# A change to a kernel

A Trainium2 kernel in raw Bass. Each change is traced through the code before it is run; then its result is given, and at the end why.

## The inputs

From the reference program:

~~~python
kernel_name = 'mk_lm_tower_d1_tok_ids2048_r4_ed7b90'
~~~

The reference program's inputs, by name, type and shape:

~~~text
x: int32 [2, 1024]
L0_tok_emb: float32 [12500, 75]
L0_tok_W: float32 [75, 512]
L0_tok_b: float32 [512]
L0_attn_W_qkv: float32 [1536, 512]
L0_attn_b_qkv: float32 [1536]
L0_attn_W_out: float32 [512, 512]
L0_attn_b_out: float32 [512]
L0_ffn_W1: float32 [7, 512, 512]
L0_ffn_Wg: float32 [7, 512, 512]
L0_ffn_W2: float32 [7, 512, 512]
L0_ffn_Ws1: float32 [512, 512]
L0_ffn_Wsg: float32 [512, 512]
L0_ffn_Ws2: float32 [512, 512]
L0_ffn_gate_w: float32 [512, 7]
L0_ffn_gate_b: float32 [7]
L0_ffn_biases: float32 [7]
~~~

## The kernel

This version passes the check below. Parts that the changes do not touch are left out, as marked.

~~~python
from contextlib import ExitStack
import concourse.bass as bass
from concourse import mybir
ALU = mybir.AluOpType
ACT = mybir.ActivationFunctionType
AXX = mybir.AxisListType.X
F32 = mybir.dt.float32
F32R = mybir.dt.float32r
BF16 = mybir.dt.bfloat16
I32 = mybir.dt.int32
P = 128
BATCH, SEQ = 2, 1024
TOKENS = BATCH * SEQ
TILES = TOKENS // P
TPB = SEQ // P
D = 512
DC = D // P
EMB = 75
HEADS, DK = 16, 32
# ... lines 20 to 23 left out
EXPERTS, TOPK = 7, 3
HID = 512
SLOTS = TOKENS * TOPK // P + EXPERTS - 1
LN_EPS = 1e-5
SCALE = float(DK) ** -0.5
NEG = -1.0e30
HF = DK // 2
QB = 512
class Chain:
    def __init__(self, eng, sem, per_iter, base):
        self.eng, self.sem, self.per_iter, self.base, self.n = eng, sem, per_iter, base, 0
    def inc(self, ins):
        self.n += 1
        return ins.then_inc(self.sem, 1)
    def wait(self):
# ... lines 39 to 71 stand in the diff
        last = pe.matmul(out, l, r, start=(i == 0), stop=(i == len(terms) - 1))
    return last
def phase_a(nc, t, keep):
    qk, v_all, ident, cs = (keep["q"], keep["k"]), keep["v"], keep["ident"], keep["cs"]
    with ExitStack() as ctx:
        sb = lambda n, s, d: ctx.enter_context(nc.sbuf_tensor("a_" + n, s, d))
        sem = lambda n: ctx.enter_context(nc.semaphore("a_" + n))
        ps = [ctx.enter_context(nc.psum_tensor(f"a_ps{i}", [P, 512], F32)) for i in range(8)]
        wh = sb("wh", [P, DC, 3 * D], F32R)
# ... lines 81 to 91 stand in the diff
        rows = sb("rows", [P, 2, EMB + 1], F32)
        rth = sb("rth", [EMB + 1, P], F32R)
        rtl = sb("rtl", [EMB + 1, P], F32R)
        h = sb("h", [P, 2, D], F32)
# ... lines 96 to 100 left out
        xn = sb("xn", [P, D], F32)
        xh = sb("xh", [P, 2, D], F32R)
        xl = sb("xl", [P, 2, D], F32R)
        qb = sb("qb", [P, 2, D], F32)
        ra = sb("ra", [P, 2, D], F32)
        rb = sb("rb", [P, 2, D], F32)
# ... lines 107 to 112 stand in the diff
        rth_ok = sem("rth_ok")
        rtl_ok = sem("rtl_ok")
        h_ps = sem("h_ps")
        h_ok = sem("h_ok")
# ... lines 117 to 134 left out
            for n in range(TILES - PEEL, TILES):
                body(n, n % 2, TILES - n)
        def uses(n, u):
            return (n - u) // 2 + 1
# ... lines 139 to 146 stand in the diff
                    sp.wait_ge(h_ok, n + 1)
                    sp.dma_start(t["h0"][bass.ds(n * P, P), :], h[:, u, :]).then_inc(h_out[u], 16)
# ... lines 149 to 154 stand in the diff
                    pool.tensor_copy(row_ids[:, u, :], ids[:, bass.ds(n, 1)]).then_inc(ids_ok, 1)
                    pool.wait_ge(ids_ok, n + 1)
                    pool.nop().then_inc(held, 1)
                    pool.indirect_dma_start(out=rows[:, u, 0:EMB], out_offset=None, in_=t["emb"],
                                            in_offset=bass.IndirectOffsetOnAxis(ap=row_ids[:, u, :], axis=0)
                                            ).then_inc(gathered[u], 16)
# ... lines 161 to 172 stand in the diff
                gather(2, 0)
                root(0)
                def body(n, u, left):
                    if left > 3:
                        pool.wait_ge(rows_t, n + 2)
                        gather(n + 3, 1 - u)
                    if left > 1:
                        root(n + 1)
                    for j in range(2):
                        pool.wait_ge(turned, n * 4 + 2 * j + 2)
                        pool.tensor_tensor(qk[j][:, bass.ds(n, 1), :].rearrange("p a d -> p (a d)"),
                                           ra[:, j, :], rb[:, j, :], ALU.add).then_inc(roped, 1)
                steps(pool, body)
                pool.wait_ge(roped, 2 * TILES + 2)
            @block.tensor
            def _(pe):
                def turn_rows(n, u):
                    pe.wait_ge(gathered[u], uses(n, u) * 16)
                    pe.transpose(ps[0][0:EMB + 1, 0:P], rows[:, u, :], ident[:, :]).then_inc(rows_t, 1)
                def embed(n, u):
                    pe.wait_ge(rtl_ok, n + 1)
                    products(pe, ps[1][:, :], [(rth[:, :], th[:, :]), (rth[:, :], tl[:, :]), (rtl[:, :], th[:, :])]
                             ).then_inc(h_ps, 1)
                def turn_x(n):
                    pe.wait_ge(xn_ok, n + 1)
                    for c in range(DC):
                        mm = pe.transpose(ps[2][:, c * P:(c + 1) * P], xn[:, c * P:(c + 1) * P], ident[:, :])
                    mm.then_inc(xt_ps, 1)
                def project(n, u, j):
# ... lines 202 to 211 stand in the diff
                        embed(n + 1, 1 - u)
                    if left > 2:
                        turn_rows(n + 2, u)
                    pe.wait_ge(xl_ok, n + 1)
                    pe.wait_ge(biased, n * 2 + 1)
                    project(n, u, 0)
                    if left > 1:
                        turn_x(n + 1)
                    pe.wait_ge(biased, n * 2 + 2)
                    project(n, u, 1)
                    pe.wait_ge(v_ok, n + 1)
                    project(n, u, 2)
                steps(pe, body)
            @block.scalar
            def _(act):
                def rows_high(n):
                    act.wait_ge(rows_t, n + 1)
                    act.activation(rth[:, :], ps[0][0:EMB + 1, 0:P], ACT.Copy).then_inc(rth_ok, 1)
                def scale_h(n, u):
                    act.wait_ge(h_ps, n + 1)
                    act.wait_ge(h_out[u], uses(n, u) * 16)
                    act.activation(h[:, u, :], ps[1][:, :], ACT.Copy, scale=float(D) ** 0.5).then_inc(h_ok, 1)
# ... lines 234 to 242 stand in the diff
                        scale_h(n + 1, 1 - u)
                    if left > 2:
                        rows_high(n + 2)
                    if left > 1:
                        x_high(n + 1, 1 - u)
                steps(act, body)
            @block.vector
            def _(dve):
                def rows_low(n):
                    dve.wait_ge(rth_ok, n + 1)
                    dve.tensor_tensor(rtl[:, :], ps[0][0:EMB + 1, 0:P], rth[:, :].bitcast(F32), ALU.subtract
                                      ).then_inc(rtl_ok, 1)
                def normalise(n, u):
# ... lines 256 to 265 left out
                    dve.tensor_scalar(xn[:, :], h[:, u, :], mv[:, 0:1], rstd[:, 0:1], ALU.subtract, ALU.mult
                                      ).then_inc(xn_ok, 1)
                def x_low(n, u):
                    dve.wait_ge(xh_ok, n + 1)
                    dve.tensor_tensor(xl[:, u, :], ps[2][:, :], xh[:, u, :].bitcast(F32), ALU.subtract
                                      ).then_inc(xl_ok, 1)
                def rotate(n, j):
# ... lines 273 to 277 left out
                    src = qb[:, j, :].rearrange("p (a d) -> p a d", a=HEADS)
                    cos = cs[:, 0, bass.ds(n * DK, DK)]
                    dve.tensor_tensor(ra[:, j, :].rearrange("p (a d) -> p a d", a=HEADS), src,
                                      cos.unsqueeze(1).broadcast_to([P, HEADS, DK]), ALU.mult).then_inc(turned, 1)
                    dst = rb[:, j, :].rearrange("p (a d) -> p a d", a=HEADS)
                    for k in range(2):
                        sin = cs[:, 1, bass.ds(n * DK + k * HF, HF)]
                        ins = dve.tensor_tensor(dst[:, :, k * HF:(k + 1) * HF], src[:, :, (1 - k) * HF:(2 - k) * HF],
                                                sin.unsqueeze(1).broadcast_to([P, HEADS, HF]), ALU.mult)
# ... lines 287 to 297 stand in the diff
                        normalise(n + 1, 1 - u)
                    if left > 2:
                        rows_low(n + 2)
                    rotate(n, 0)
# ... lines 302 to 305 left out
                    dve.tensor_tensor(v_all[:, bass.ds(n, 1), :].rearrange("p a d -> p (a d)"),
# ... lines 307 to 309 left out
def phase_b(nc, t, keep):
    qk, v_all, ident, identb = (keep["q"], keep["k"]), keep["v"], keep["ident"], keep["identb"]
    with ExitStack() as ctx:
        sb = lambda n, s, d: ctx.enter_context(nc.sbuf_tensor("b_" + n, s, d))
        sem = lambda n: ctx.enter_context(nc.semaphore("b_" + n))
        bank = lambda n: ctx.enter_context(nc.psum_tensor("b_" + n, [P, QB], F32))
# ... lines 316 to 323 left out
        vu = sb("vu", [P, BATCH, TPB, P], F32)
        ones = sb("ones", [P, DK], F32)
        SPB = QB // P
        mx = sb("mx", [P, HPG, TPB], F32)
        mx2 = sb("mx2", [P, 2, HPG, TPB - SPB], F32)
        mxt = sb("mxt", [HPG * TPB, P], F32R)
# ... lines 330 to 334 left out
        high = sem("high")
        low = sem("low")
# ... lines 337 to 345 left out
        st = sem("st")
# ... lines 347 to 356 left out
        RECS = 8
        pieces = [(qt, h, s) for qt in range(TPB) for h in range(HPG) for s in range(0, (qt + 1) * P, QB)]
        NM = len(pieces)
        def offset(i):
# ... lines 361 to 370 stand in the diff
            return out + [(0.3, ("combine", 0)), (1.5, ("maxima", 0))]
        def attend(with_next, with_split):
            FROM, TO = 0.08, 0.93
            ready = prepare() if with_next else []
            total = sum(c for c, _ in ready)
            work = sum(QB - offset(i) for i in range(NB))
            plan, done, at, parts = [], 0.0, 0.0, []
            for i in range(NB):
                for h in range(HPG):
                    plan.append(("score_t", i * HPG + h))
                    at += (QB - offset(i)) / HPG / work
                    while ready and done + ready[0][0] <= total * (at - FROM) / (TO - FROM) + 1e-6:
                        c, s = ready.pop(0)
                        done += c
                        plan.append(s)
                    if h == 1 and i > 0:
                        plan.append(("weigh", i - 1))
                    elif h == HPG - 1 and i > 0:
                        plan.append(("sum", i - 1))
                        if blocks[i][1] == 0:
                            parts = [("norm", (blocks[i - 1][0], r)) for r in range(RECS)]
                    elif parts:
                        plan.append(parts.pop(0))
# ... lines 394 to 399 left out
        for _, (kind, what) in prepare():
            if kind == "combine":
                continue
            users += [("turn", 2 * what), ("turn", 2 * what + 1)] if kind == "turn" else [(kind, what)]
        def ring_bank(user):
            return ring[users.index(user) % RING]
        def units(eng, begin, step):
# ... lines 407 to 415 left out
            for _, (kind, what) in prepare():
# ... lines 417 to 424 left out
        def chunk(j, b, g, k):
            a = qk[j][:, b * TPB + k, bass.ds(g * P, P)]
            return a.rearrange("p (h d) -> p h d", h=HPG)
        assert BATCH == 2
        with nc.Block() as block:
            @block.sync
            def _(sp):
                def step(kind, what, n, b, g):
                    if kind == "maxima":
                        sp.wait_ge(mxt_ok, n + 2)
                        sp.dma_start(q3t[KS:KS + 1, b, :, :].rearrange("o h (k q) -> o (h k) q", q=P).bitcast(F32),
                                     mxt[:, :].bitcast(F32)).then_inc(row_in, 16)
                sp.dma_start(keep["out_w"][:, :, :], t["out_w"].rearrange("(c p) n -> p c n", p=P)
                             ).then_inc(keep["out_w_in"], 16)
                units(sp, None, step)
                sp.wait_ge(row_in, 16 * UNITS)
                sp.wait_ge(keep["out_w_in"], 16)
            @block.gpsimd
            def _(pool):
                pool.memset(ones[:, :], 1.0).then_inc(set_, 1)
                pool.wait_ge(set_, 1)
                pool.nop().then_inc(norm, 1)
                def values(n, b, g):
                    if not (isinstance(n, int) and n == 0):
                        pool.wait_ge(pv, n * NB)
                    pool.tensor_copy(vu[:, b, :, :], v_all[:, b * TPB:(b + 1) * TPB, bass.ds(g * P, P)]).then_inc(v_in, 1)
                def step(kind, what, n, b, g):
                    if kind == "norm" and what[1] == RECS - 1:
                        Q = what[0]
                        pool.wait_ge(rec_ok, (n * NQ + Q + 2) * RECS)
                        pool.wait_ge(pv_out, n * NQ + Q + 2)
                        pool.tensor_tensor(qk[0][:, b * TPB + Q * SPB:b * TPB + (Q + 1) * SPB, bass.ds(g * P, P)],
                                           pvs[:, :].rearrange("p (a q) -> p a q", q=P),
                                           rec[:, :].rearrange("p (a q) -> p a q", q=P), ALU.mult).then_inc(norm, 1)
                    elif kind == "split" and what == 0 and isinstance(n, int) and n == 0:
                        pool.wait_ge(v_in, 1)
                        pool.memset(k3t[KS:KS + 1, :, :, :].bitcast(F32), 1.0).then_inc(set_, 1)
                        pool.wait_ge(set_, 2)
                units(pool, values, step)
                pool.wait_ge(norm, UNITS * NQ + 1)
            @block.tensor
            def _(pe):
                pe.nop().then_inc(turned, 4)
                pe.nop().then_inc(pv, NB)
                def free(n, user):
# ... lines 470 to 472 left out
                    done_, per = {"turn": (t_in, 2 * TPB), "score": (mx_ok, NM), "maxima": (mxt_ok, 1)}[kind]
                    pe.wait_ge(done_, n * per + per * own + i + 1)
                def turn(n, b, k):
                    for j, src in enumerate((q3, k3)):
                        user = ("turn", 2 * k + j)
                        pe.wait_ge(low, n * 2 * TPB + 2 * k + j + 1)
                        free(n, user)
                        for h in range(HPG):
                            mm = pe.transpose(ring_bank(user)[0:KS, h * P:(h + 1) * P],
                                              src[:, k % 2, h, :].bitcast(F32), ident[:, :])
                        mm.then_inc(turned, 1)
                def score(n, b, p):
                    qt, h, s = pieces[p]
                    out = ring_bank(("score", p))
                    if h == 0 and s == 0:
                        pe.wait_ge(t_in, n * 2 * TPB + 2 * TPB + 2 * qt + 2)
                    free(n, ("score", p))
                    w = min(QB, (qt + 1) * P - s)
                    diag = s + w == (qt + 1) * P
                    mm = pe.matmul(out[:, 0:w], q3t[0:KS, b, h, qt * P:(qt + 1) * P], k3t[0:KS, b, h, s:s + w],
                                   start=True, stop=not diag)
                    if diag:
                        mm = pe.matmul(out[:, w - P:w], identb[:, :], keep["mask_q"][:, :], start=False, stop=True)
                    mm.then_inc(smax, 1)
                def maxima(n, b):
                    pe.wait_ge(mx_all, n + 1)
                    free(n, ("maxima", 0))
                    pe.transpose(ring_bank(("maxima", 0))[0:HPG * TPB, 0:P], mx[:, :, :].rearrange("p h k -> p (h k)"),
                                 ident[:, :]).then_inc(mxt_ps, 1)
                def score_t(n, b, j):
# ... lines 503 to 511 left out
                    if diag:
                        mm = pe.matmul(sc_t[j % ST][:, 0:P], identb[:, :], keep["mask_k"][:, :], start=False, stop=True)
                    mm.then_inc(st, 1)
# ... lines 515 to 542 left out
            def _(act):
                act.nop().then_inc(t_in, 2 * TPB)
# ... lines 545 to 547 left out
                def highs(n, b, g, k):
                    act.wait_ge(turned, n * 2 * TPB + 2 * k + 2)
                    for j, (dst, at) in enumerate(((q3, slice(0, 2 * DK)), (k3, slice(0, KS)))):
                        out = dst[:, k % 2, :, at].rearrange("p h (r d) -> p h r d", d=DK)
                        out = out if j == 0 else out[:, :, 0:3:2, :]
                        act.activation(out, chunk(j, b, g, k).unsqueeze(2).broadcast_to([P, HPG, 2, DK]), ACT.Copy
                                       ).then_inc(high, 1)
                def step(kind, what, n, b, g):
                    if kind == "turn":
                        k = what
                        for j, dst in enumerate((q3t, k3t)):
                            act.wait_ge(turned, n * 2 * TPB + 2 * k + j + 1 + 4)
                            act.activation(dst[0:KS, b, :, k * P:(k + 1) * P], ring_bank(("turn", 2 * k + j))[0:KS, :]
                                           .rearrange("p (h q) -> p h q", h=HPG), ACT.Copy).then_inc(t_in, 1)
# ... lines 562 to 566 left out
                    elif kind == "maxima":
                        act.wait_ge(mxt_ps, n + 1)
                        act.activation(mxt[:, :], ring_bank(("maxima", 0))[0:HPG * TPB, 0:P], ACT.Copy, scale=-1.0).then_inc(mxt_ok, 1)
                    elif kind == "score_t":
                        j = what
                        w = QB - offset(j // HPG)
                        act.wait_ge(st, n * NH + j + 1)
# ... lines 574 to 577 left out
                    elif kind == "sum" and (what == NB - 1 or blocks[what + 1][1] == 0):
# ... lines 579 to 581 left out
                        act.activation(pvs[:, :], acc[0][:, :], ACT.Copy).then_inc(pv_out, 1)
                units(act, None, step)
            @block.vector
            def _(dve):
# ... lines 586 to 588 left out
                def lows(n, b, g, k):
                    for j, (dst, hi, lo) in enumerate(((q3, 0, 2), (k3, 0, 1))):
                        dve.wait_ge(high, n * 2 * TPB + 2 * k + j + 1)
                        dve.tensor_tensor(dst[:, k % 2, :, lo * DK:(lo + 1) * DK], chunk(j, b, g, k),
                                          dst[:, k % 2, :, hi * DK:(hi + 1) * DK].bitcast(F32), ALU.subtract
                                          ).then_inc(low, 1)
                def step(kind, what, n, b, g):
# ... lines 596 to 600 left out
                    elif kind == "score":
                        qt, h, s = pieces[what]
# ... lines 603 to 624 left out
MATS = 3
class Weights:
    def __init__(self, nc, ctx, t):
        self.t = t
        self.W = ctx.enter_context(nc.sbuf_tensor("W", [P, 2, MATS, 2, DC, HID], F32R))
        self.stage = ctx.enter_context(nc.sbuf_tensor("stage", [P, MATS, DC * HID], F32))
        self.landed = [ctx.enter_context(nc.semaphore(f"w_landed{m}")) for m in range(MATS)]
        self.w_hi = ctx.enter_context(nc.semaphore("w_hi"))
        self.w_lo = ctx.enter_context(nc.semaphore("w_lo"))
# ... lines 634 to 637 left out
    def load(self, sp, l, expert=None):
        if not (isinstance(l, int) and l == 0):
            sp.wait_ge(self.w_lo, l * MATS)
        for m in range(MATS):
            src = self.t[("ws1", "wsg", "ws2")[m]] if expert is None else \
                self.t[("w1", "wg", "w2")[m]][bass.ds(expert, 1), :, :, :].rearrange("a p c n -> p (a c) n")
            sp.dma_start(self.stage[:, m, :].rearrange("p (c n) -> p c n", c=DC), src).then_inc(self.landed[m], 16)
    def split_high(self, act, l, m):
        act.wait_ge(self.landed[m], l * 16 + 16)
        act.activation(self.part(l, m, 0), self.stage[:, m, :], ACT.Copy).then_inc(self.w_hi, 1)
    def split_low(self, dve, l, m):
        dve.wait_ge(self.w_hi, l * MATS + m + 1)
        dve.tensor_tensor(self.part(l, m, 1), self.stage[:, m, :], self.part(l, m, 0).bitcast(F32),
                          ALU.subtract).then_inc(self.w_lo, 1)
    def wait(self, pe, l, m):
        pe.wait_ge(self.w_lo, l * MATS + m + 1)
def phase_c(nc, t, keep, logits, weights):
    heads, ident = keep["q"], keep["ident"]
    with ExitStack() as ctx:
        sb = lambda n, s, d: ctx.enter_context(nc.sbuf_tensor("c_" + n, s, d))
        sem = lambda n: ctx.enter_context(nc.semaphore("c_" + n))
        pair = lambda n: [ctx.enter_context(nc.psum_tensor(f"c_{n}{u}", [P, D], F32)) for u in range(2)]
        ps_o, ps_x, ps_g = pair("ps_o"), pair("ps_x"), pair("ps_g")
        wh = sb("wh", [P, DC, D], F32R)
        wl = sb("wl", [P, DC, D], F32R)
# ... lines 663 to 670 left out
        xn = sb("xn", [P, 2, D], F32)
# ... lines 672 to 679 left out
        const_in = sem("const_in")
# ... lines 681 to 717 left out
        with nc.Block() as block:
            @block.sync
            def _(sp):
                sp.dma_start(gw[:, :, :], t["gate_w"].rearrange("(c p) e -> p c e", p=P)).then_inc(const_in, 16)
                sp.dma_start(gb[:, :], t["gate_b"].partition_broadcast(P)).then_inc(const_in, 16)
                sp.dma_start(ob[:, :], t["out_b"].partition_broadcast(P)).then_inc(const_in, 16)
                for u in range(2):
                    sp.nop().then_inc(h_out[u], 16)
                    sp.nop().then_inc(x_out[u], 16)
                def load(m, u):
                    if not isinstance(m, int) or m >= 2:
                        sp.wait_ge(hb_ok, m - 1)
                    sp.dma_start(hin[:, u, :], t["h0"][bass.ds(m * P, P), :]).then_inc(h_in[u], 16)
                    if isinstance(m, int) and m == 1:
                        weights.load(sp, 0)
                def store_h(m, u):
                    sp.wait_ge(h_ok, m + 1 + FREE)
                    sp.dma_start(t["out"][bass.ds(m * P, P), :], h[:, u, :]).then_inc(h_out[u], 16)
                def store_x(m, u):
                    sp.wait_ge(xn_ok, m + 1 + FREE)
                    sp.dma_start(t["xn"][bass.ds(m * P, P), :], xn[:, u, :]).then_inc(x_out[u], 16)
                steps(sp, (load, 4), (store_h, 1), (store_x, 0))
                for u in range(2):
                    sp.wait_ge(h_out[u], 8 * TILES + 16)
                    sp.wait_ge(x_out[u], 8 * TILES + 16)
            @block.gpsimd
            def _(pool):
                pool.memset(nhalf[:, :], -0.5).then_inc(const_set, 1)
                pool.wait_ge(const_set, 1)
                pool.wait_ge(const_in, 48)
                def bias(m, u):
                    pool.wait_ge(h_in[u], uses(m, u) * 16)
                    pool.wait_ge(h_ok, m + 1)
                    pool.tensor_tensor(hb[:, u, :], hin[:, u, :], ob[:, :], ALU.add).then_inc(hb_ok, 1)
                def root(m, u):
                    pool.wait_ge(var_ok, m + 1)
                    pool.tensor_tensor(rstd[:, u, :], mv[:, u, 1:2], nhalf[:, :], ALU.pow).then_inc(rstd_ok, 1)
                steps(pool, (bias, 2), (root, 1))
            @block.tensor
            def _(pe):
                pe.wait_ge(const_in, 48)
                for s in (proj, xt_ps, gate):
                    pe.nop().then_inc(s, FREE)
                pe.wait_ge(wl_ok, DC)
                def project(m, u):
                    pe.wait_ge(al_ok, m + 1)
                    pe.wait_ge(h_ok, m + 1)
                    products(pe, ps_o[u][:, :], [(a[:, u, c * P:(c + 1) * P], w[:, c, :])
                                                 for c in range(DC) for a, w in ((ah, wh), (ah, wl), (al, wh))]
                             ).then_inc(proj, 1)
                def turn(m, u):
                    pe.wait_ge(xn_ok, m + 1 + FREE)
                    pe.wait_ge(xt_ok, m + 1)
                    for c in range(DC):
                        mm = pe.transpose(ps_x[u][:, c * P:(c + 1) * P], xn[:, u, c * P:(c + 1) * P], ident[:, :])
                    mm.then_inc(xt_ps, 1)
                def weigh(m, u):
                    pe.wait_ge(xt_ok, m + 1 + FREE)
                    pe.wait_ge(gate_ok, m + 1)
                    products(pe, ps_g[u][:, 0:EXPERTS], [(xt[:, u, c * P:(c + 1) * P], gw[:, c, :]) for c in range(DC)]
                             ).then_inc(gate, 1)
                steps(pe, (project, 2), (weigh, -1), (turn, 0))
            @block.scalar
            def _(act):
                act.nop().then_inc(xt_ok, FREE)
                act.wait_ge(keep["out_w_in"], 16)
                for c in range(DC):
                    act.activation(wh[:, c, :], keep["out_w"][:, c, :], ACT.Copy).then_inc(wh_ok, 1)
                def high(m, u):
                    act.wait_ge(proj, m + 1)
                    act.activation(ah[:, u, :], heads[:, bass.ds(m, 1), :].rearrange("p a d -> p (a d)"), ACT.Copy
                                   ).then_inc(ah_ok, 1)
                def out(m, u):
                    act.wait_ge(xt_ps, m + 1 + FREE)
                    act.wait_ge(gate, m + 1)
                    act.activation(xt[:, u, :], ps_x[u][:, :], ACT.Copy).then_inc(xt_ok, 1)
                def split(m, u):
                    if isinstance(m, int) and 0 <= m - FIRST_SPLIT < MATS:
                        weights.split_high(act, 0, m - FIRST_SPLIT)
                steps(act, (high, 3), (out, 0), (split, 0))
            @block.vector
            def _(dve):
                for s in (h_ok, xn_ok, gate_ok):
                    dve.nop().then_inc(s, FREE)
                dve.wait_ge(const_in, 48)
# ... lines 803 to 806 left out
                def low(m, u):
                    dve.wait_ge(ah_ok, m + 1)
                    dve.tensor_tensor(al[:, u, :], heads[:, bass.ds(m, 1), :].rearrange("p a d -> p (a d)"),
                                      ah[:, u, :].bitcast(F32), ALU.subtract).then_inc(al_ok, 1)
# ... lines 811 to 838 left out
def routing(nc, ctx, t, logits, plan):
    E, T = EXPERTS, TILES
    PAD = 8
    sb = lambda n, s, d=F32: ctx.enter_context(nc.sbuf_tensor("r_" + n, s, d))
    sem = lambda n: ctx.enter_context(nc.semaphore("r_" + n))
# ... lines 844 to 847 left out
    before = sb("before", [P, P], BF16)
# ... lines 849 to 866 left out
    sp_ = sb("sp", [P, T, E])
# ... lines 868 to 874 left out
    base = sb("base", [P, E])
    end = sb("end", [P, E])
# ... lines 877 to 893 left out
    const_in = sem("const_in")
# ... lines 895 to 907 left out
    def load(sp):
        sp.dma_start(bb[:, :], t["biases"].partition_broadcast(P)).then_inc(const_in, 16)
    def constants(pool):
# ... lines 911 to 915 left out
        pool.affine_select(out=tri[:, :, :], in_=tri[:, :, :], compare_op=ALU.is_gt, fill=0.0, base=0,
                           pattern=[[1, E], [-1, E]], channel_multiplier=0).then_inc(pset, 1)
        pool.affine_select(out=before[:, :], in_=ones_f[:, :], compare_op=ALU.is_gt, fill=0.0, base=0,
                           pattern=[[1, P]], channel_multiplier=-1).then_inc(pset, 1)
# ... lines 920 to 938 left out
    def select(dve):
        TT, TS, RED = dve.tensor_tensor, dve.tensor_scalar, dve.tensor_reduce
        dve.wait_ge(const_in, 16)
# ... lines 942 to 961 left out
    def rows(dve):
# ... lines 963 to 1012 left out
        step(dve, dve.tensor_copy(plan["load"][:, :], isf[:, :]))
# ... lines 1014 to 1022 left out
def experts(nc, t, keep, logits, plan, weights, routed):
    ident = keep["ident"]
    N = SLOTS if routed else TILES
    pre = "d_" if routed else "s_"
    with ExitStack() as ctx:
        sb = lambda n, s, d: ctx.enter_context(nc.sbuf_tensor(pre + n, s, d))
        sem = lambda n: ctx.enter_context(nc.semaphore(pre + n))
# ... lines 1030 to 1075 left out
        with nc.allow_low_precision(reason="whole numbers, written as int32"), nc.Block() as block:
            @block.sync
            def _(sp):
                def load_pairs(n, r):
                    sp.dma_start(pairs[:, r, :], t["table"][bass.ds(n * P, P), :]).then_inc(pair_in[r], 16)
                def load_x(n, u):
                    sp.dma_start(x[:, u, :], t["xn"][bass.ds(n * P, P), :]).then_inc(x_in[u], 16)
# ... lines 1083 to 1115 left out
                if routed:
                    runs = value(sp, "run", N - 1, 0, EXPERTS - 1)
                    for m in range(MATS):
                        sp.wait_ge(weights.landed[m], runs * 16 + 64)
                        sp.nop().then_inc(held, 1)
            @block.gpsimd
            def _(pool):
# ... lines 1123 to 1185 left out
            @block.tensor
            def _(pe):
                def turn_x(n, u):
# ... lines 1189 to 1191 left out
                    for c in range(DC):
                        mm = pe.transpose(ps_x[:, c * P:(c + 1) * P], x[:, u, c * P:(c + 1) * P], ident[:, :])
                    mm.then_inc(x_ps, 1)
                def three(out, ah, al, l, m):
                    return products(pe, out, [(a[:, c * P:(c + 1) * P], weights.chunk(l, m, part, c))
                                              for c in range(DC) for a, part in ((ah, 0), (ah, 1), (al, 0))])
                def load_of(n):
                    return value(pe, "run", n, 0, EXPERTS - 1) + 1 if routed else 0
                def down(n, l):
                    weights.wait(pe, l, 2)
# ... lines 1202 to 1206 left out
                def body(n, r, left):
# ... lines 1208 to 1210 left out
                    weights.wait(pe, l, 0)
# ... lines 1212 to 1215 left out
                    weights.wait(pe, l, 1)
# ... lines 1217 to 1226 left out
                    for c in range(DC):
                        mm = pe.transpose(ps_h[:, c * P:(c + 1) * P], hs[:, c * P:(c + 1) * P], ident[:, :])
# ... lines 1229 to 1233 left out
            @block.scalar
            def _(act):
                def x_high(n, u):
                    act.wait_ge(x_ps, n + 1)
                    act.activation(xh[:, u, :], ps_x[:, :], ACT.Copy).then_inc(xh_ok, 1)
                def out(n, r):
# ... lines 1240 to 1243 left out
                    act.activation(y[:, r % 2, :], ps_y[:, :], ACT.Copy, scale=scale).then_inc(y_ok, 1)
                x_high(0, 0)
                def body(n, r, left):
# ... lines 1247 to 1254 left out
                    act.activation(hh[:, :], ps_h[:, :], ACT.Copy).then_inc(hh_ok, 1)
                    if not routed:
                        if isinstance(n, int) and n == 1:
                            route["exponentials"](act)
                        if 2 <= left <= 4:
                            weights.split_high(act, 1, 4 - left)
                    elif first_:
                        for m in range(MATS):
                            weights.split_high(act, 2, m)
                    else:
                        with act.If(value(act, "load", n, 0, 1) > 0):
                            l = value(act, "run", n, 0, EXPERTS - 1) + 2
                            for m in range(MATS):
                                weights.split_high(act, l, m)
# ... lines 1269 to 1271 left out
            @block.vector
            def _(dve):
                def x_low(n, u):
                    dve.wait_ge(xh_ok, n + 1)
                    dve.tensor_tensor(xl[:, u, :], ps_x[:, :], xh[:, u, :].bitcast(F32), ALU.subtract
                                      ).then_inc(xl_ok, 1)
                x_low(0, 0)
                def body(n, r, left):
                    first_ = isinstance(n, int) and n == 0
                    dve.wait_ge(sg_ok, n + 1)
                    dve.wait_ge(u_ps, n + 1)
                    dve.tensor_tensor(hs[:, :], ps_u[:, :], sg[:, :], ALU.mult).then_inc(hs_ok, 1)
                    if left > 1:
                        x_low(n + 1, 1 - r % 2)
                    dve.wait_ge(hh_ok, n + 1)
                    dve.tensor_tensor(hl[:, :], ps_h[:, :], hh[:, :].bitcast(F32), ALU.subtract).then_inc(hl_ok, 1)
                    if not routed:
                        if isinstance(n, int) and 1 <= n <= len(route["dve"]):
                            route["dve"][n - 1](dve)
                        if 2 <= left <= 4:
                            weights.split_low(dve, 1, 4 - left)
                    elif first_:
                        for m in range(MATS):
                            weights.split_low(dve, 2, m)
                    else:
                        with dve.If(value(dve, "load", n, 0, 1) > 0):
                            l = value(dve, "run", n, 0, EXPERTS - 1) + 2
                            for m in range(MATS):
# ... lines 1300 to 1339 stand in the diff
        t[w] = t[w].rearrange("e (c p) n -> e p c n", p=P)
    for w in ("ws1", "wsg", "ws2"):
        t[w] = t[w].rearrange("(c p) n -> p c n", p=P)
    t["h0"] = nc.dram_tensor("h0", [TOKENS, D], F32).ap()
    t["xn"] = nc.dram_tensor("xn", [TOKENS + P, D], F32).ap()
    t["table"] = nc.dram_tensor("table", [SLOTS * P, 2], I32).ap()
    with ExitStack() as ctx:
        sb = lambda n, s, d: ctx.enter_context(nc.sbuf_tensor(n, s, d))
        keep = {
            "ident": sb("ident", [P, P], F32), "identb": sb("identb", [P, P], BF16),
            "mask_q": sb("mask_q", [P, P], BF16), "mask_k": sb("mask_k", [P, P], BF16),
        }
        logits = sb("logits", [P, TILES, EXPERTS], F32)
        plan = {
            "row": sb("plan_row", [P, TOPK, TILES], I32), "pair": sb("plan_pair", [P, TOPK, TILES, 2], I32),
            "run": sb("plan_run", [P, SLOTS], I32), "load": sb("plan_load", [P, SLOTS], I32),
            "next": sb("plan_next", [P, SLOTS], I32), "first": sb("plan_first", [P, 2], I32),
        }
        keep["q"] = sb("q", [P, TILES, D], F32)
        keep["out_w"] = sb("out_w", [P, DC, D], F32)
        keep["out_w_in"] = ctx.enter_context(nc.semaphore("out_w_in"))
        with ExitStack() as c2:
            sb2 = lambda n, s, d: c2.enter_context(nc.sbuf_tensor(n, s, d))
# ... lines 1363 to 1369 stand in the diff
        phase_c(nc, t, keep, logits, weights)
        experts(nc, t, keep, logits, plan, weights, routed=False)
        experts(nc, t, keep, logits, plan, weights, routed=True)
def rotations():
# ... lines 1374 to 1378 left out
    both = both.reshape(2, TPB, P, DK).transpose(2, 0, 1, 3).reshape(P, 2, 1, TPB * DK)
    return np.ascontiguousarray(np.broadcast_to(both, (P, 2, BATCH, TPB * DK)).reshape(P, 2, TILES * DK), np.float32)
def kernel(x, L0_tok_emb, L0_tok_W, L0_tok_b, L0_attn_W_qkv, L0_attn_b_qkv, L0_attn_W_out, L0_attn_b_out,
# ... lines 1382 to 1387 left out
    arrays = {
        "ids": a(x).reshape(TILES, P).T,
        "emb": a(L0_tok_emb),
        "tok_w": np.concatenate([a(L0_tok_W), a(L0_tok_b)[None]], 0),
        "qkv_w": a(L0_attn_W_qkv).reshape(HEADS, 3, DK, D).transpose(3, 1, 0, 2).reshape(D, 3 * D),
# ... lines 1393 to 1398 left out
        "cs": rotations(),
# ... lines 1400 to 1402 left out
    t = {k[3:]: nc.dram_tensor(k, v.shape, mybir.dt.from_np(v.dtype), kind="ExternalInput").ap()
         for k, v in arrays.items()}
    t["out"] = nc.dram_tensor("out", [TOKENS + P, D], F32, kind="ExternalOutput").ap()
    build(nc, t)
    r = run_bass_kernel_spmd(nc, [arrays], core_ids=[0])
    return r.results[0]["out"][:TOKENS].reshape(BATCH, SEQ, D)
~~~

## The check

Each version is built for the chip and then run in the instruction-level simulator with its race detector on. The run must end, and the outputs must be finite and agree with the reference within bounds. A version can fail by a data race, a semaphore race, a deadlock, NaN or inf, wrong values, a read of memory that it has not written, or a refusal by the build. The simulator fills memory that was never written with NaN and refuses most reads of bytes that still belong to an earlier tile.

## Change 1, to the kernel above

~~~diff
--- before.py
+++ after.py
@@ -39,33 +39,6 @@
         self.eng.wait_ge(self.sem, self.base * self.per_iter + self.n)
     def done(self):
         assert self.n == self.per_iter, (self.n, self.per_iter)
-def split_load(nc, ctx, sb, sem, name, jobs):
-    n = len(jobs)
-    SL = min(n, 4)
-    stage = sb(name + "_stage", [P, SL, max(hi.shape[1] for _, hi, _ in jobs)], F32)
-    landed = [sem(f"{name}_landed{u}") for u in range(SL)]
-    high = sem(name + "_high")
-    low = sem(name + "_low")
-    def st(i):
-        rows, cols = jobs[i][1].shape
-        return stage[0:rows, i % SL, 0:cols]
-    with nc.Block() as block:
-        @block.sync
-        def _(sp):
-            for i, (src, hi, lo) in enumerate(jobs):
-                if i >= SL:
-                    sp.wait_ge(low, i - SL + 1)
-                sp.dma_start(st(i), src).then_inc(landed[i % SL], 16)
-        @block.scalar
-        def _(act):
-            for i, (src, hi, lo) in enumerate(jobs):
-                act.wait_ge(landed[i % SL], 16 * (i // SL + 1))
-                act.activation(hi, st(i), ACT.Copy).then_inc(high, 1)
-        @block.vector
-        def _(dve):
-            for i, (src, hi, lo) in enumerate(jobs):
-                dve.wait_ge(high, i + 1)
-                dve.tensor_tensor(lo, st(i), hi.bitcast(F32), ALU.subtract).then_inc(low, 1)
 def products(pe, out, terms):
     last = None
     for i, (l, r) in enumerate(terms):
@@ -81,11 +54,15 @@
         wl = sb("wl", [P, DC, 3 * D], F32R)
         th = sb("th", [EMB + 1, D], F32R)
         tl = sb("tl", [EMB + 1, D], F32R)
-        with ExitStack() as c2:
-            sb2 = lambda n, s, d: c2.enter_context(nc.sbuf_tensor("a_" + n, s, d))
-            jobs = [(t["tok_w"], th[0:EMB + 1, :], tl[0:EMB + 1, :])]
-            jobs += [(t["qkv_w"][c * P:(c + 1) * P, :], wh[:, c, :], wl[:, c, :]) for c in range(DC)]
-            split_load(nc, c2, sb2, lambda n: c2.enter_context(nc.semaphore("a_" + n)), "w", jobs)
+        v_flat = v_all[:, :, :].rearrange("p t d -> p (t d)")
+        W3 = 3 * D
+        weights = [(t["tok_w"], v_flat[0:EMB + 1, DC * W3:DC * W3 + D], th[:, :], tl[:, :])]
+        weights += [(t["qkv_w"][c * P:(c + 1) * P, :], v_flat[:, c * W3:(c + 1) * W3], wh[:, c, :], wl[:, c, :])
+                    for c in range(DC)]
+        w_in = [sem(f"w_in{i}") for i in range(len(weights))]
+        w_high = sem("w_high")
+        w_low = sem("w_low")
+        const = setup(nc, ctx, t, keep)
         ids = sb("ids", [P, TILES], I32)
         row_ids = sb("row_ids", [P, 2, 1], I32)
         bias = sb("bias", [P, 3 * D], F32)
@@ -107,6 +84,7 @@
         held = sem("held")
         const_in = sem("const_in")
         const_set = sem("const_set")
+        ids_in = sem("ids_in")
         ids_ok = sem("ids_ok")
         gathered = [sem(f"gathered{u}") for u in range(2)]
         rows_t = sem("rows_t")
@@ -139,8 +117,11 @@
         with nc.Block() as block:
             @block.sync
             def _(sp):
-                sp.dma_start(ids[:, :], t["ids"]).then_inc(const_in, 16)
+                sp.dma_start(ids[:, :], t["ids"]).then_inc(ids_in, 16)
+                for i, (src, room, high, low) in enumerate(weights):
+                    sp.dma_start(room, src).then_inc(w_in[i], 16)
                 sp.dma_start(bias[:, :], t["qkv_b"].partition_broadcast(P)).then_inc(const_in, 16)
+                const["load"](sp)
                 for u in range(2):
                     sp.nop().then_inc(h_out[u], 16)
                 def store(n, u, left):
@@ -149,6 +130,7 @@
                 steps(sp, store)
                 for u in range(2):
                     sp.wait_ge(h_out[u], 8 * TILES + 16)
+                const["end"](sp)
             @block.gpsimd
             def _(pool):
                 def gather(n, u):
@@ -161,12 +143,13 @@
                 def root(n):
                     pool.wait_ge(var_ok, n + 1)
                     pool.tensor_tensor(rstd[:, :], mv[:, 1:2], nhalf[:, :], ALU.pow).then_inc(rstd_ok, 1)
+                const["make"](pool)
                 pool.nop().then_inc(roped, 2)
                 pool.memset(rows[:, :, :], 1.0).then_inc(const_set, 1)
                 pool.memset(eps[:, :], LN_EPS).then_inc(const_set, 1)
                 pool.memset(nhalf[:, :], -0.5).then_inc(const_set, 1)
                 pool.wait_ge(const_set, 3)
-                pool.wait_ge(const_in, 32)
+                pool.wait_ge(ids_in, 16)
                 gather(0, 0)
                 gather(1, 1)
                 pool.wait_ge(rows_t, 1)
@@ -202,10 +185,13 @@
                     products(pe, ps[3 + j][:, :],
                              [(a[:, u, c * P:(c + 1) * P], w[:, c, j * D:(j + 1) * D])
                               for c in range(DC) for a, w in ((xh, wh), (xh, wl), (xl, wh))]).then_inc(proj, 1)
+                pe.wait_ge(const["made"], 2)
                 turn_rows(0, 0)
+                pe.wait_ge(w_low, 1)
                 embed(0, 0)
                 turn_rows(1, 1)
                 turn_x(0)
+                pe.wait_ge(w_low, len(weights))
                 def body(n, u, left):
                     if left > 1:
                         pe.wait_ge(h_ok, n + 1)
@@ -234,9 +220,16 @@
                 def x_high(n, u):
                     act.wait_ge(xt_ps, n + 1)
                     act.activation(xh[:, u, :], ps[2][:, :], ACT.Copy).then_inc(xh_ok, 1)
+                def weight_high(i):
+                    src, room, high, low = weights[i]
+                    act.wait_ge(w_in[i], 16)
+                    act.activation(high, room, ACT.Copy).then_inc(w_high, 1)
+                weight_high(0)
                 rows_high(0)
                 scale_h(0, 0)
                 rows_high(1)
+                for i in range(1, len(weights)):
+                    weight_high(i)
                 x_high(0, 0)
                 def body(n, u, left):
                     if left > 1:
@@ -287,11 +280,20 @@
                     ins.then_inc(turned, 1)
                 dve.nop().then_inc(biased, 2)
                 dve.nop().then_inc(v_ok, 1)
-                dve.wait_ge(const_in, 32)
+                def weight_low(i):
+                    src, room, high, low = weights[i]
+                    dve.wait_ge(w_high, i + 1)
+                    dve.tensor_tensor(low, room, high.bitcast(F32), ALU.subtract).then_inc(w_low, 1)
                 dve.wait_ge(const_set, 3)
+                weight_low(0)
                 rows_low(0)
                 normalise(0, 0)
                 rows_low(1)
+                for i in range(1, len(weights)):
+                    weight_low(i)
+                dve.wait_ge(const_in, 16)
+                dve.wait_ge(const["cs_in"], 16)
+                dve.wait_ge(w_low, len(weights))
                 x_low(0, 0)
                 def body(n, u, left):
                     if left > 1:
@@ -361,10 +363,11 @@
             Q, kt = blocks[i]
             return max(0, kt * P - Q * QB)
         def prepare():
-            out = [(1.0, ("turn", 0))]
+            AHEAD = 2
+            out = [(1.0, ("turn", k)) for k in range(AHEAD)]
             for qt in range(TPB):
-                if qt + 1 < TPB:
-                    out.append((1.0, ("turn", qt + 1)))
+                if qt + AHEAD < TPB:
+                    out.append((1.0, ("turn", qt + AHEAD)))
                 for p, (t_, h, s) in enumerate(pieces):
                     if t_ == qt:
                         out.append((0.1 + min(QB, (qt + 1) * P - s) * 1.05e-3, ("score", p)))
@@ -1300,40 +1303,40 @@
                                 weights.split_low(dve, l, m)
                         dve.nop()
                 steps(dve, body)
-def setup(nc, t, keep):
+def setup(nc, ctx, t, keep):
     ident, identb, cs = keep["ident"], keep["identb"], keep["cs"]
-    with ExitStack() as ctx:
-        zeros = ctx.enter_context(nc.sbuf_tensor("zeros", [P, D], F32))
-        none = ctx.enter_context(nc.sbuf_tensor("none", [P, SLOTS, 2], I32))
-        none_ok = ctx.enter_context(nc.semaphore("none_ok"))
-        put = ctx.enter_context(nc.semaphore("put"))
-        zero = ctx.enter_context(nc.semaphore("zero"))
-        cs_in = ctx.enter_context(nc.semaphore("cs_in"))
-        with nc.Block() as block:
-            @block.sync
-            def _(sp):
-                sp.dma_start(cs[:, :, :], t["cs"]).then_inc(cs_in, 16)
-                sp.wait_ge(zero, 1)
-                sp.dma_start(t["xn"][TOKENS:TOKENS + P, :], zeros[:, :]).then_inc(cs_in, 16)
-                sp.dma_start(t["out"][TOKENS:TOKENS + P, :], zeros[:, :]).then_inc(cs_in, 16)
-                sp.wait_ge(none_ok, 2)
-                sp.dma_start(t["table"].rearrange("(s p) w -> p s w", p=P), none[:, :, :]).then_inc(cs_in, 16)
-                sp.wait_ge(cs_in, 64)
-            @block.gpsimd
-            def _(pool):
-                pool.memset(zeros[:, :], 0.0).then_inc(zero, 1)
-                pool.wait_ge(zero, 1)
-                for out in (ident, identb):
-                    pool.affine_select(out=out[:, :], in_=zeros[:, 0:P], compare_op=ALU.not_equal, fill=1.0, base=0,
-                                       pattern=[[-1, P]], channel_multiplier=1).then_inc(put, 1)
-                pool.affine_select(out=keep["mask_q"][:, :], in_=zeros[:, 0:P], compare_op=ALU.is_ge, fill=NEG, base=0,
-                                   pattern=[[-1, P]], channel_multiplier=1).then_inc(put, 1)
-                pool.affine_select(out=keep["mask_k"][:, :], in_=zeros[:, 0:P], compare_op=ALU.is_ge, fill=NEG, base=0,
-                                   pattern=[[1, P]], channel_multiplier=-1).then_inc(put, 1)
-                pool.iota(none[:, :, 0:1], pattern=[[0, SLOTS]], base=TOKENS, channel_multiplier=1).then_inc(none_ok, 1)
-                pool.memset(none[:, :, 1:2], 0).then_inc(none_ok, 1)
-                pool.wait_ge(put, 4)
-                pool.wait_ge(none_ok, 2)
+    zeros = ctx.enter_context(nc.sbuf_tensor("zeros", [P, D], F32))
+    none = ctx.enter_context(nc.sbuf_tensor("none", [P, SLOTS, 2], I32))
+    none_ok = ctx.enter_context(nc.semaphore("none_ok"))
+    made = ctx.enter_context(nc.semaphore("made"))
+    zero = ctx.enter_context(nc.semaphore("zero"))
+    cs_in = ctx.enter_context(nc.semaphore("cs_in"))
+    cleared = ctx.enter_context(nc.semaphore("cleared"))
+    def load(sp):
+        sp.dma_start(cs[:, :, :], t["cs"]).then_inc(cs_in, 16)
+        sp.wait_ge(zero, 1)
+        sp.dma_start(t["xn"][TOKENS:TOKENS + P, :], zeros[:, :]).then_inc(cleared, 16)
+        sp.dma_start(t["out"][TOKENS:TOKENS + P, :], zeros[:, :]).then_inc(cleared, 16)
+        sp.wait_ge(none_ok, 2)
+        sp.dma_start(t["table"].rearrange("(s p) w -> p s w", p=P), none[:, :, :]).then_inc(cleared, 16)
+    def end(sp):
+        sp.wait_ge(cs_in, 16)
+        sp.wait_ge(cleared, 48)
+    def make(pool):
+        pool.memset(zeros[:, :], 0.0).then_inc(zero, 1)
+        pool.wait_ge(zero, 1)
+        for out in (ident, identb):
+            pool.affine_select(out=out[:, :], in_=zeros[:, 0:P], compare_op=ALU.not_equal, fill=1.0, base=0,
+                               pattern=[[-1, P]], channel_multiplier=1).then_inc(made, 1)
+        pool.affine_select(out=keep["mask_q"][:, :], in_=zeros[:, 0:P], compare_op=ALU.is_ge, fill=NEG, base=0,
+                           pattern=[[-1, P]], channel_multiplier=1).then_inc(made, 1)
+        pool.affine_select(out=keep["mask_k"][:, :], in_=zeros[:, 0:P], compare_op=ALU.is_ge, fill=NEG, base=0,
+                           pattern=[[1, P]], channel_multiplier=-1).then_inc(made, 1)
+        pool.iota(none[:, :, 0:1], pattern=[[0, SLOTS]], base=TOKENS, channel_multiplier=1).then_inc(none_ok, 1)
+        pool.memset(none[:, :, 1:2], 0).then_inc(none_ok, 1)
+        pool.wait_ge(made, 4)
+        pool.wait_ge(none_ok, 2)
+    return {"load": load, "end": end, "make": make, "made": made, "cs_in": cs_in}
 def build(nc, t):
     t = dict(t)
     for w in ("w1", "wg", "w2"):
@@ -1363,7 +1366,6 @@
             keep["k"] = sb2("k", [P, TILES, D], F32)
             keep["v"] = sb2("v", [P, TILES, D], F32)
             with nc.sbuf_tensor("cs", [P, 2, TILES * DK], F32) as keep["cs"]:
-                setup(nc, t, keep)
                 phase_a(nc, t, keep)
             phase_b(nc, t, keep)
         weights = Weights(nc, ctx, t)
~~~

### Trace

1. Hunks in order.
 - `split_load` goes: its staging tile, its `landed`/`high`/`low` semaphores and its own block.
 - `phase_a` head: `v_flat` views over `keep["v"]`, the list `weights`, semaphores `w_in[0..4]`, `w_high`, `w_low`, and a call of `setup`.
 - `ids_in` is new. SP loads ids, five weights, bias, then runs `const["load"]`, with `const["end"]` after the stores.
 - Pool runs `const["make"]` first and waits `ids_in` instead of `const_in` 32.
 - PE gains waits on `made` 2, `w_low` 1 and `w_low` 5.
 - ACT gains `weight_high(i)`; DVE gains `weight_low(i)` and waits on `const_in` 16, `cs_in` 16, `w_low` 5.
 - `prepare()` in phase b uses `AHEAD = 2`, which reorders turns against scores and so the `users` ring.
 - `setup` becomes closures; `put` becomes `made`, and `cs_in` splits into `cs_in` and `cleared`. The call in `build` goes.

2. Bounds of the staging rooms. `keep["v"]` is `[P, 16, 512]`, 8192 floats a partition. `W3` = 1536. Room c covers c*1536 to (c+1)*1536, so room 4 of the list ends at 6144. The token room is `v_flat[0:76, 6144:6656]`. All five are disjoint and inside 8192. Shapes match: `[128,1536]` to `wh[:, c, :]`, and `[76,512]` to `th`. The operands of `weight_low` are SBUF, all starting at partition 0, so the two-quadrant warning does not apply.

3. Space. The staging tile was freed before `ids`, so it gave nothing to the later peak; `zeros` (2048 B) and `none` (54*2*4 = 432 B) now live through phase a.
 - Outside phase a: constants 1280, logits 448, plan 1232, q/k/v 98304, out_w 8192, cs 4096, together 113552.
 - Printed phase a tiles: wh and wl 49152, th and tl 4096, ids and row_ids 72, bias 6144, rows 608, rth and rtl 1024, h 4096, xn 2048, and xh, xl, qb, ra, rb 20480, together 87720.
 - With 2480 more: 203752 B, against about 212992 usable. Lines 96 to 100 are left out, but the names used from there (`mv`, `rstd`, `nhalf`, `eps`) are small columns. It fits.

4. Does a weight travel safely? SP: `sp.dma_start(room, src).then_inc(w_in[i], 16)`, one semaphore per load, so no shared count. ACT waits `w_in[i]` 16, writes `high`, then `w_high`. DVE waits `w_high` i+1, reads room and high, writes `low`, then `w_low`. Only ACT raises `w_high` and only DVE raises `w_low`; the Trainium skill gives ScalarE and VectorE strict FIFO queues, so counts 1 to 5 name jobs 0 to 4. PE's `w_low` 1 covers `tl` directly and `th` through the chain; `w_low` 5 covers all of `wh` and `wl`.

5. Can V values overwrite a room still in use? V is written by DVE into `v_all[:, bass.ds(n, 1), :]` in `body`. Tile 0 lands on floats 0 to 511, part of room c = 0. Before `body`, DVE does `dve.wait_ge(w_low, len(weights))`, the completion of its own five reads. ACT's reads finished before `w_high` 5, which the last `weight_low` awaited, and the DMAs finished before those. The explicit wait also covers same-engine pipelining. Closed.

6. Does the prologue deadlock? Trace it with the counts.
 - Pool: `make` raises `zero` to 1, `made` to 4, `none_ok` to 2 and depends on no other engine. Then `const_set` 3, `ids_in` 16, gathers 0 and 1.
 - SP: loads, then `zero` 1 and `none_ok` 2, both from `make`; then the `h_out` nops.
 - PE: `made` 2, turn 0 raises `rows_t` to 1. ACT after `weight_high(0)` runs `rows_high(0)`, `rth_ok` 1. DVE after `weight_low(0)` runs `rows_low(0)`, `rtl_ok` 1. PE has `w_low` 1, embeds, `h_ps` 1.
 - ACT: `scale_h(0, 0)` needs `h_ps` 1 and `h_out[0]` 16, the latter from SP's nop. DVE normalises, Pool's `root(0)` answers, PE does `turn_rows(1, 1)` and `turn_x(0)` with `xn_ok` 1.
 - ACT `rows_high(1)` needs `rows_t` 2, then weights 1 to 4. DVE `rows_low(1)` needs `rth_ok` 2, then `weight_low` 1 to 4. PE reaches `w_low` 5; `x_high(0, 0)` has `xt_ps` 1; `x_low` follows.
 Every wait points at something issued earlier, so no cycle.

7. Are `rth` and `rtl` overwritten early by row 1? ACT's `rows_high(1)` follows its `h_ps` 1 wait, which is the end of embed 0. `rows_low(1)` waits `rth_ok` 2, so it inherits that. Bank `ps[0]` is rewritten by turn 1 only after embed's `rtl_ok` 1. Closed.

8. Constants without the old block barrier. `ident` is first read in phase a by PE, after `made` 2. Pool raises `made` for ident and then identb. Could a later affine_select raise it before ident's? Completion of a Pool instruction means all eight cores are done with it, and each core takes instructions in FIFO order, so the second completion implies the first. `identb` and both masks are read in phase b, after the block ends, and Pool itself waits `made` 4. `cs` is read by DVE in `rotate`, after `cs_in` 16, raised now by the cs load alone.

9. `const_in` now totals 16, from bias only. Printed waits in this phase are DVE's 16, and the ids moved to `ids_in`, which Pool waits. No printed wait for 32 remains; lines left out could hold one, though none is shown. `cleared` receives three increments of 16 and is awaited only at 48, so no partial count is trusted. `zeros` and `none` stay allocated until that wait, since `end` runs inside the block and their scope is phase a's. The padded DRAM rows are read later only.

10. Phase b with `AHEAD` 2. The list becomes turn 0, turn 1, then turn 2, scores of qt 0, turn 3, scores of qt 1, up to turn 7 before scores of qt 5; qt 6 and 7 add no turn. Each turn appears once and in rising order, so `t_in` and `turned` counts keep their meaning. Scores total 4*4 + 4*8 = 48 and users stay 16 + 48 + 1 = 65. `score` still waits `t_in` to 2*qt+2 within its unit.

11. Does the double buffer `q3`/`k3` by `k % 2` survive two turns in a row? `highs(k)` waits `turned` at n*16 + 2k + 2, of which 4 is the initial nop, so real turns through k-2 are complete. For k = 2 that is 6, or two real turns: both transposes of k = 0, the last readers of slot 0. For k = 7: 16, twelve real, chunks 0 to 5. PE's `turn` waits `low` at 2k+j+1, so data are ready. The guards are independent of the score order.

12. Does the ring follow? `ring_bank` uses `users.index(user) % RING` and `users` is rebuilt from `prepare()`. `free` waits the preceding user's consumer, with counts per kind in order; its first lines are left out. All engines walk the same plan, so bank reuse waits refer to earlier plan entries. Where `highs` and `lows` are issued from is in lines 407 to 424, 562 to 566 and 596 to 600; with plan-order issue, a producer one or two turns ahead depends only on earlier turns. Costs are only permuted, so `total` stays and `TO` = 0.93 still drains the list. No failing line is printed.

13. Weighing. The riskiest access is V's storage doubling as weight staging, closed by `dve.wait_ge(w_low, len(weights))` before any V write. The next is `ident` without a block barrier, closed by `pe.wait_ge(const["made"], 2)`. The residual risk lies in the unprinted unit driver under the new turn order. The forecast is that the version passes.

Verdict before the run: it passes the check (chance of passing: 87 in 100).

### Result

The version passed the check.

## Why change 1 passed

A near version deadlocked:

~~~text
DeadlockException: Deadlock detected!
simulate(): machine quiescent with 7 timeline(s) still parked — deadlock:
  The program has branches, so an instruction said to be still to come may never run.
  Core 0: DVE is stuck at I-726 (EventSemaphore, just before kernel.py:263): a_const_in (Sem114) is 16 and must be >= 32. Everything found on this core that adds to it has run; SP I-58 (DMACopy, kernel.py:123) is the last in program order.
  Core 0: PL is stuck at I-180 (TensorTensor, kernel.py:145): a_var_ok (Sem127) is 1 and must be >= 2. DVE I-752 (TensorScalarPtr, kernel.py:257) would add 1, but comes 11 instructions after I-726, where DVE is stuck; 4 more instructions would add to it.
[cut]
~~~

From that version to this one:

~~~diff
--- before.py
+++ after.py
@@ -144,4 +144,5 @@
                     pool.wait_ge(var_ok, n + 1)
                     pool.tensor_tensor(rstd[:, :], mv[:, 1:2], nhalf[:, :], ALU.pow).then_inc(rstd_ok, 1)
+                const["make"](pool)
                 pool.nop().then_inc(roped, 2)
                 pool.memset(rows[:, :, :], 1.0).then_inc(const_set, 1)
@@ -152,5 +153,4 @@
                 gather(0, 0)
                 gather(1, 1)
-                const["make"](pool)
                 pool.wait_ge(rows_t, 1)
                 gather(2, 0)
@@ -292,5 +292,5 @@
                 for i in range(1, len(weights)):
                     weight_low(i)
-                dve.wait_ge(const_in, 32)
+                dve.wait_ge(const_in, 16)
                 dve.wait_ge(const["cs_in"], 16)
                 dve.wait_ge(w_low, len(weights))
~~~

The change moves the ids load off `const_in`: `sp.dma_start(ids[:, :], t["ids"]).then_inc(ids_in, 16)`. That leaves one printed increment of 16 on `const_in`, from the bias load, so every wait on it had to come down from 32. Pool's became `pool.wait_ge(ids_in, 16)`, and DVE's became `dve.wait_ge(const_in, 16)`.

The near version kept `dve.wait_ge(const_in, 32)`. The message says `a_const_in` is 16 and must be >= 32, and that everything found that adds to it has run. DVE parks there. Pool's park is a consequence: it waits `var_ok` 2, which DVE would raise only after the stuck wait. The rule, from code and message, is that a wait above the sum of all its increments never ends.

The near version also ran `const["make"](pool)` after the two gathers. That did not stop it: Pool was already past `make`, and DVE had raised `var_ok` once, which takes PE past `pe.wait_ge(const["made"], 2)`.

The borrowed V storage is safe because `dve.wait_ge(w_low, len(weights))` precedes every V write. `cs` has its own `cs_in`, awaited before `rotate`.

The trace in hindsight. Step 9 decided it: it recounted `const_in` as 16 from bias only and matched DVE's wait to it, which is the exact point where the near version stops. Steps 5 and 8 close the staging and constant risks. The byte sum of 203752, the 48 scores, the 65 users and the `turned` counts in step 11 all recompute. Step 9 left open a wait for 32 in left-out lines, and step 12 rested on the unit driver in left-out lines; the pass settles both in the simulator, with nothing shown for the chip.

To carry over. When a load is moved from a shared semaphore to one of its own, add up the increments left on the old semaphore and compare the sum with every remaining wait on it, on each engine.
